# A change to a kernel

A Trainium2 kernel in raw Bass. Each change is traced through the code before it is run; then its result is given, and at the end why.

## The inputs

From the reference program:

~~~python
kernel_name = 'mk_xattn_ffn_d1_seqx_r8_5ba744'
~~~

The reference program's inputs, by name, type and shape:

~~~text
x: float32 [16, 256, 128]
ctx_768: float32 [16, 1601, 96]
L0_xattn_Wq: float32 [128, 1024]
L0_xattn_Wk: float32 [96, 1024]
L0_xattn_Wv: float32 [96, 1024]
L0_xattn_Wo: float32 [1024, 128]
L0_xattn_bo: float32 [128]
L0_ffn_router_weight: float32 [32, 128]
L0_ffn_router_bias: float32 [32]
L0_ffn_gate_w: float32 [32, 64, 128]
L0_ffn_up_w: float32 [32, 64, 128]
L0_ffn_down_w: float32 [32, 128, 64]
L0_ffn_shared_gate_w: float32 [128, 128]
L0_ffn_shared_up_w: float32 [128, 128]
L0_ffn_shared_down_w: float32 [128, 128]
~~~

## The kernel

This version passes the check below. Parts that the changes do not touch are left out, as marked.

~~~python
from contextlib import ExitStack
import concourse.bass as bass
from concourse import mybir
ALU = mybir.AluOpType
ACT = mybir.ActivationFunctionType
AX = mybir.AxisListType
F32 = mybir.dt.float32
F32R = mybir.dt.float32r
I32 = mybir.dt.int32
P = 128
BANK = 512
TOP_K, N_EGROUP, TOPK_EGROUP, ROUTE_SCALE = 4, 4, 2, 2.5
EPS = 1e-5
BIG = 1e30
def xattn_moe(nc, x, ctx, Wq, Wk, Wv, Wo, bo, router_w, router_b, gate_w, up_w, down_w,
              sh_gate_w, sh_up_w, sh_down_w, out):
    B, NQ, D = x.shape
    _, NC, DC = ctx.shape
    INNER = Wq.shape[1]
    DH = 64
    H = INNER // DH
    E, EI, _ = gate_w.shape
    SCALE = float(DH) ** -0.5
    assert D == P and NQ == 2 * P and H == 16 and EI * 2 == P and sh_gate_w.shape[0] == P
    GH = 4
    GQ = GH * NQ
    NGB = H // GH
    NG = B * NGB
    FULL = NC // P
    TAIL = NC - FULL * P
    S = FULL + 1
    QT = 4
    SPAD = NGB * QT
    MAXW = 402
    DOUBLES = 4 * MAXW - NC
    NM = 4 * (GQ // P)
    T = B * NQ // P
    NCH = T // 4
    NP = E // 2 + 1
    YW = D + 1
    OW = DC + 1
    stack = ExitStack()
    with stack:
        def sb(where, name, shape, dt=F32):
            return where.enter_context(nc.sbuf_tensor(name, shape, dt))
        def sem(name):
            return stack.enter_context(nc.semaphore(name))
        x1 = sb(stack, "x1", [P, T + 2, D])
# ... lines 49 to 59 left out
        xnT = sb(att, "xnT", [P, (B + 1) * NQ])
        A_all = sb(att, "A_all", [P, H, DC])
        B_all = sb(att, "B_all", [OW, H, YW])
        A_stage = sb(att, "A_stage", [P, GH, DC])
        nat = sb(att, "nat", [P, 2, SPAD, DC])
        c_stage = sb(att, "c_stage", [P, QT, DC])
        cT_hi = sb(att, "cT_hi", [OW, 2, SPAD * P], F32R)
        cT_lo = sb(att, "cT_lo", [DC, 2, SPAD * P], F32R)
        v_hi = sb(att, "v_hi", [P, 2, SPAD, OW], F32R)
        v_lo = sb(att, "v_lo", [P, 2, SPAD, OW], F32R)
# ... lines 70 to 76 left out
        with ExitStack() as early:
# ... lines 78 to 80 left out
            Wo_sb = sb(early, "Wo_sb", [P, INNER // P, D])
            WT = sb(early, "WT", [P, 2, 3, P])
        p_full = sb(att, "p_full", [P, 2, GQ])
        p_hi = sb(att, "p_hi", [P, 4, GQ], F32R)
        p_lo = sb(att, "p_lo", [P, 4, GQ], F32R)
# ... lines 86 to 98 left out
        before = sb(moe, "before", [P, N_EGROUP, N_EGROUP])
# ... lines 100 to 121 left out
        h_lo = sb(moe, "h_lo", [P, 3, BANK], F32R)
        yT = sb(moe, "yT", [P, BANK])
        st = stack.enter_context(nc.psum_tensor("st", [P, 2, 2, BANK], F32))
        op = stack.enter_context(nc.psum_tensor("op", [P, 2, BANK], F32))
        side = stack.enter_context(nc.psum_tensor("side", [P, 2, BANK], F32))
        s_x = sem("x_landed")
        s_w = sem("attn_weights_landed")
        s_nat = [sem("context_landed_even"), sem("context_landed_odd")]
        s_id = sem("identity_ready")
        s_set = sem("buffers_preset")
        s_link = sem("vector_step_done")
        s_plink = sem("pool_step_done")
        s_var = sem("variances_ready")
        s_std = sem("deviations_ready")
        s_xn = sem("tokens_normalised")
        s_xt = sem("tokens_turned")
        s_xT = sem("turned_tokens_kept")
        s_wt = sem("weights_turned")
        s_wT = sem("turned_weights_kept")
        s_ab = sem("weight_products_made")
        s_abk = sem("weight_products_kept")
# ... lines 143 to 145 left out
        s_drain = sem("side_job_used")
        s_ch = sem("context_hi_kept")
        s_v = sem("values_split")
        s_qh = sem("queries_hi_kept")
        s_mc = sem("maxima_combined")
        s_ml = sem("maxima_row_landed")
        s_qk = sem("scores_made")
        s_ex = sem("probabilities_made")
        s_lo = sem("probabilities_lo_kept")
        s_pv = sem("output_accumulated")
        s_oe = sem("output_kept")
        s_mr = sem("router_landed")
        s_mw = sem("moe_weights_landed")
        s_mp = sem("moe_constants_ready")
        s_kt = sem("moe_weights_turned")
        s_kh = sem("moe_weights_hi_kept")
        s_kd = sem("moe_weights_kept")
        s_lg = sem("router_logits_made")
        s_ls = sem("router_exponentials_kept")
# ... lines 165 to 179 left out
        s_hl = sem("hidden_lo_kept")
        s_dn = sem("hidden_projected")
        s_yk = sem("turned_output_kept")
        s_yt = sem("output_turned_back")
        s_fin = sem("chunk_finished")
        s_out = sem("chunk_stored")
        x_tok = x.rearrange("b (q p) d -> p (b q) d", p=P)
        out_tok = out.rearrange("b (q p) d -> p (b q) d", p=P)
        both = lambda t: t.rearrange("p a b -> p (a b)")
        SLOTS = {2: ("MM", "MM"), 3: ("MM", "MM"), 4: ("MC", "MM"), 5: ("MM", "MM"), 6: ("MM", "MM"),
                 7: ("MM", "MY"), 8: ("MM", "MY"), 9: ("MM", "MY"), 10: ("MM", "MMY"), 11: ("", "T"),
                 12: ("", "QQ")}
        order = "".join(a + b for a, b in SLOTS.values())
        job_at = {kind: [j for j, o in enumerate(order) if o == kind] for kind in "MCYTQ"}
        assert len(job_at["M"]) == NM
        J_Q, J_C, J_M, J_T, J_Y = job_at["Q"], job_at["C"][0], job_at["M"], job_at["T"][0], job_at["Y"]
        JOBS = len(order)
        J0_Q, J0_M, J0_T, J0_Q1 = NGB, NGB + 2, NGB + 2 + NM, NGB + 3 + NM
        JOBS0 = J0_Q1 + 2
        assert JOBS % 2 == 0
        def bank0(j):
            return side[:, j % 2, :]
        def bank(j):
            return side[:, (JOBS0 + j) % 2, :]
        a_ps, b_ps = (side[:, 1, :], op[:, 1, :]), (op[:, 0, :], st[:, 0, 1, :])
        w_banks = (op[:, 0, :], op[:, 1, :], side[:, 1, :])
        turned = (side[:, 0, :], st[:, 1, 0, :])
        def rows(s):
            return P if s < FULL else TAIL
        def slot(s):
            return s % 3 if s < S - 1 else 3
        def groups(eng, body, before=None, peel=0):
            with eng.Fori(0, B // 2) as bb:
                for par in range(2):
                    if before:
                        before(eng.snap(bb * 2 + par), bb, par)
                    with eng.Fori(0, NGB - peel) as i:
                        body(eng.snap(bb * (2 * NGB) + (par * NGB) + i), bb * 2 + par, i, par)
                    for i in range(NGB - peel, NGB):
                        body(eng.snap(bb * (2 * NGB) + (par * NGB + i)), bb * 2 + par, i, par)
        wturns = [(lo, min(lo + 4, 3 * NP)) for lo in range(0, 3 * NP, 4)]
        def pieces(lo, hi, gate_up, down):
            cut = min(max(2 * NP, lo), hi)
            if cut > lo:
                yield gate_up[:, :, :, :].rearrange("p a b c -> p (a b) c")[:, lo:cut, :], slice(0, cut - lo)
            if hi > cut:
                yield down[:, cut - 2 * NP:hi - 2 * NP, :], slice(cut - lo, hi - lo)
        def pieces_kept(j):
            return sum(1 if lo >= 2 * NP or hi <= 2 * NP else 2 for lo, hi in wturns[:j + 1])
        def chunks(eng, body):
            body(0, 0, True)
            with eng.Fori(1, NCH) as c:
                body(c, eng.snap(c * NP), False)
        def after_attention(eng):
            eng.wait_ge(s_drain, JOBS0 + JOBS * NG + GH)
            eng.wait_ge(s_v, NG + NGB)
            eng.wait_ge(s_As, NG + 2)
            eng.wait_ge(s_ml, 16 * NG + 16)
            for par in range(2):
                eng.wait_ge(s_nat[par], 48 * (B // 2 + 1))
        block = stack.enter_context(nc.Block())
        @block.sync
        def _(sp):
            sp.dma_start(x1[:, 2:T + 2, :], x_tok).then_inc(s_x, 16)
            def load_context(batch, par):
                src = ctx[batch, 0:FULL * P, :].rearrange("(p t) d -> p t d", t=FULL)
                sp.dma_start(nat[:, par, 0:FULL, :], src).then_inc(s_nat[par], 16)
                sp.dma_start(nat[0:TAIL, par, FULL, :], ctx[batch, FULL * P:NC, :]).then_inc(s_nat[par], 16)
                sp.dma_start(nat[TAIL:TAIL + DOUBLES, par, FULL, :],
                             ctx[batch, 0:DOUBLES, :]).then_inc(s_nat[par], 16)
            sp.wait_ge(s_set, 1)
            load_context(0, 0)
            sp.dma_start(Wq_sb[:, :], Wq).then_inc(s_w, 16)
            sp.dma_start(Wk_sb[:, :], Wk).then_inc(s_w, 16)
            sp.dma_start(Wv_sb[:, :], Wv).then_inc(s_w, 16)
            sp.dma_start(Wo_sb[:, :, :], Wo.rearrange("(c p) n -> p c n", p=P)).then_inc(s_w, 16)
            sp.dma_start(bo_rows[:, :], bo.rearrange("(a d) -> a d", a=1).to_broadcast([P, D])).then_inc(s_w, 16)
            load_context(1, 1)
            def send_max_row(used, slot):
                sp.wait_ge(s_drain, used)
                sp.dma_start(qT_hi[DC:OW, slot, :].bitcast(F32).rearrange("o (a b) -> o a b", b=P),
                             m_row[:, :].bitcast(F32)).then_inc(s_ml, 16)
            send_max_row(J0_T + 1, 0)
            def before(b, bb, par):
                sp.wait_ge(s_v, b * NGB + NGB)
                sp.wait_ge(s_cs, b * NGB + NGB)
                load_context((bb * 2 + (par + 2)) % B, par)
            def body(G, b, i, par):
                send_max_row(G * JOBS + (JOBS0 + J_T + 1), (i + 1) % 2)
            groups(sp, body, before)
            after_attention(sp)
            sp.dma_start(rw_nat[:, :], router_w).then_inc(s_mr, 16)
            sp.dma_start(rb_rows[:, :], router_b.rearrange("(a e) -> a e", a=1).to_broadcast([P, E])).then_inc(s_mr, 16)
            for k, (w, shared) in enumerate(((gate_w, sh_gate_w), (up_w, sh_up_w))):
                for two in range(2):
                    src = w.rearrange("(c t) i h -> t i c h", t=2)[two]
                    sp.dma_start(w_nat[two * EI:(two + 1) * EI, k, 0:NP - 1, :], src).then_inc(s_mw, 16)
                sp.dma_start(w_nat[:, k, NP - 1, :], shared).then_inc(s_mw, 16)
            sp.dma_start(w_nat[:, 2, 0:NP - 1, :].rearrange("p c (t i) -> p (c t) i", t=2),
                         down_w.rearrange("e h i -> h e i")).then_inc(s_mw, 16)
            sp.dma_start(w_nat[:, 2, NP - 1, :], sh_down_w).then_inc(s_mw, 16)
            with sp.Fori(0, NCH) as c:
                sp.wait_ge(s_fin, c + 2)
                sp.dma_start(out_tok[:, bass.ds(c * 4, 4), :], x1[:, bass.ds(c * 4 + 2, 4), :]).then_inc(s_out, 16)
            sp.wait_ge(s_out, 16 * NCH)
        @block.gpsimd
        def _(pool):
            steps = [0]
            def link(ins):
                steps[0] += 1
                ins.then_inc(s_plink, 1)
                pool.wait_ge(s_plink, steps[0])
            link(pool.memset(ident[:, :], 0.0))
            pool.affine_select(out=ident[:, :], in_=ident[:, :], compare_op=ALU.not_equal, fill=1.0,
                               base=0, pattern=[[-1, P]], channel_multiplier=1).then_inc(s_id, 1)
            pool.wait_ge(s_id, 1)
            def stage_A(g):
                pool.tensor_copy(A_stage[:, :, :], A_all[:, bass.ds(g * GH, GH), :]).then_inc(s_As, 1)
            def stage_context(i, par):
                pool.tensor_copy(c_stage[:, :, :], nat[:, par, bass.ds(i * QT, QT), :]).then_inc(s_cs, 1)
            def split_values(count, i, par):
                tiles = bass.ds(i * QT, QT)
                pool.tensor_copy(v_hi[:, par, tiles, 0:DC], nat[:, par, tiles, :]).then_inc(s_vh, 1)
                pool.wait_ge(s_vh, count + 1)
                pool.tensor_tensor(v_lo[:, par, tiles, 0:DC], nat[:, par, tiles, :],
                                   v_hi[:, par, tiles, 0:DC].bitcast(F32), ALU.subtract).then_inc(s_v, 1)
            pool.wait_ge(s_nat[0], 48)
            for i in range(NGB):
# ... lines 308 to 310 left out
            for i in range(NGB):
                split_values(i, i, 0)
            pool.wait_ge(s_abk, H // 2)
            stage_A(0)
            pool.wait_ge(s_w, 80)
# ... lines 316 to 319 left out
            pool.wait_ge(s_fill, J0_Q + 2)
            stage_A(1)
            def body(G, b, i, par):
                pool.wait_ge(s_fill, G * JOBS + JOBS0)
                pool.wait_ge(s_nat[1 - par], (b // 2) * 48 + 48 * (par + 1))
                stage_context(i, 1 - par)
                stage_A((i + 2) % NGB)
                pool.wait_ge(s_oe, G + 1)
                split_values(G + NGB, i, 1 - par)
            groups(pool, body)
            after_attention(pool)
            pool.memset(score[:, T:T + 4, :], 0.0).then_inc(s_mp, 1)
            pool.memset(choice[:, :, E:E + TOP_K], -BIG).then_inc(s_mp, 1)
            pool.memset(w_cat[:, :, 2 * E:P], 0.0).then_inc(s_mp, 1)
            link(pool.memset(before[:, :, :], 0.0))
            for a in range(1, N_EGROUP):
                pool.memset(before[:, a, 0:a], 1.0).then_inc(s_mp, 1)
            link(pool.memset(sel_plain[:, :, :], 0.0))
            pick = sel_plain[:, :, :].rearrange("p c (t i) -> p c t i", t=2)
# ... lines 339 to 344 left out
            with pool.Fori(0, NCH) as c:
                n = pool.snap(c * NP)
                for q in range(NP):
                    pool.wait_ge(s_hh, n + (q + 1))
                    pool.tensor_tensor(h_lo[:, q % 3, :], hid[:, q % 3, :], h_hi[:, q % 3, :].bitcast(F32),
                                       ALU.subtract).then_inc(s_hl, 1)
        @block.tensor
        def _(pe):
# ... lines 353 to 356 left out
            def turn_tokens(k, u, base):
                pe.wait_ge(s_xn, k * 4 + (base + u + 1))
                pe.wait_ge(s_xT, k * 4 + (base + u + 1))
                for t in range(4):
                    mm = pe.transpose(st[:, u % 2, u // 2, t * P:(t + 1) * P], xn[:, u % 2, t, :], ident[:, :])
                mm.then_inc(s_xt, 1)
            def turn_context(where, count):
                pe.wait_ge(s_cs, count)
                for t in range(QT):
                    mm = pe.transpose(where[0:DC, t * P:(t + 1) * P], c_stage[:, t, :], ident[:, :])
                mm.then_inc(s_fill, 1)
            def bank_free0(j):
                pe.wait_ge(s_drain, j - 1)
            for i in range(NGB):
                if i >= 2:
                    bank_free0(i)
                turn_context(bank0(i), i + 1)
            pe.wait_ge(s_w, 80)
            pe.wait_ge(s_drain, NGB)
            def turn_weights(c):
                if c >= 2:
                    pe.wait_ge(s_wT, c - 1)
                cols, o = slice(c * P, (c + 1) * P), turned[c % 2]
                pe.transpose(o[:, 0:P], Wq_sb[:, cols], ident[:, :])
                pe.transpose(o[:, P:P + DC], Wk_sb[:, cols], ident[0:DC, 0:DC])
                pe.transpose(o[:, 2 * P:2 * P + DC], Wv_sb[:, cols], ident[0:DC, 0:DC]).then_inc(s_wt, 1)
            turn_weights(0)
            for c in range(H // 2):
                if c + 1 < H // 2:
                    turn_weights(c + 1)
                pe.wait_ge(s_wT, c + 1)
                if c:
                    pe.wait_ge(s_abk, c)
                for j in range(2):
                    r = slice(j * DH, (j + 1) * DH)
                    pe.matmul(a_ps[j][:, 0:DC], WT[r, c % 2, 0, :], WT[r, c % 2, 1, 0:DC], start=True, stop=True)
                    mm = pe.matmul(b_ps[j][0:DC, 0:P], WT[r, c % 2, 2, 0:DC], Wo_sb[r, c, :], start=True, stop=True)
                mm.then_inc(s_ab, 1)
            pe.wait_ge(s_abk, H // 2)
            with pe.Fori(0, NCH // 4) as k:
                for u in range(4):
                    turn_tokens(k, u, 0)
            def project_queries(where, k, batch):
                for h in range(2):
                    mm = pe.matmul(where[0:DC, h * NQ:(h + 1) * NQ], A_stage[:, 2 * k + h, :],
                                   xnT[:, bass.ds(batch * NQ, NQ)], start=True, stop=True)
                mm.then_inc(s_fill, 1)
            def max_scores(where, k, par):
                tile, part = k % (NM // 4), k // (NM // 4)
                pe.matmul(where[:, 0:MAXW], qT_max[:, tile * P:(tile + 1) * P],
                          cT_hi[0:DC, par, part * MAXW:(part + 1) * MAXW],
                          start=True, stop=True).then_inc(s_fill, 1)
            def turn_maxima(where, g):
                pe.wait_ge(s_mc, g + 1)
                pe.transpose(where[0:NM // 4, 0:P], m_neg[:, :], ident[:, :]).then_inc(s_fill, 1)
            pe.wait_ge(s_set, 9)
            pe.wait_ge(s_xT, NCH + 4)
            pe.wait_ge(s_As, 1)
            for k in range(2):
                bank_free0(J0_Q + k)
                project_queries(bank0(J0_Q + k), k, 0)
            pe.wait_ge(s_qh, 4)
            for k in range(NM):
                bank_free0(J0_M + k)
                max_scores(bank0(J0_M + k), k, 0)
            bank_free0(J0_T)
            turn_maxima(bank0(J0_T), 0)
            pe.wait_ge(s_As, 2)
            for k in range(2):
                bank_free0(J0_Q1 + k)
                project_queries(bank0(J0_Q1 + k), k, 0)
            def scores(s, i, par):
                m = rows(s)
                keys = slice(s * P, s * P + m)
                for j in range(2):
                    cols = slice(j * BANK, (j + 1) * BANK)
                    o = st[0:m, s % 2, j, :]
                    pe.matmul(o, cT_hi[:, par, keys], qT_hi[:, i % 2, cols], start=True, stop=False)
                    pe.matmul(o, cT_hi[0:DC, par, keys], qT_lo[:, i % 2, cols], start=False, stop=False)
                    mm = pe.matmul(o, cT_lo[:, par, keys], qT_hi[0:DC, i % 2, cols], start=False, stop=True)
                mm.then_inc(s_qk, 1)
            def weigh(s, par):
                m = rows(s)
                for j in range(2):
                    cols = slice(j * BANK, (j + 1) * BANK)
                    o = op[0:OW, j, :]
                    pe.matmul(o, v_hi[0:m, par, s, :], p_hi[0:m, slot(s), cols], start=(s == 0), stop=False)
                    pe.matmul(o, v_hi[0:m, par, s, :], p_lo[0:m, slot(s), cols], start=False, stop=False)
                    mm = pe.matmul(o, v_lo[0:m, par, s, :], p_hi[0:m, slot(s), cols], start=False,
                                   stop=(s == S - 1))
                mm.then_inc(s_pv, 1)
            def project_head(where, h, g):
                for q in range(2):
                    at = h * NQ + q * P
                    mm = pe.matmul(where[:, q * YW:(q + 1) * YW], oT[:, at:at + P],
                                   B_all[:, g * GH + h, :], start=True, stop=True)
                mm.then_inc(s_fill, 1)
            def body(G, b, i, par):
                n = pe.snap(G * S)
                jobs = pe.snap(G * JOBS + JOBS0)
                def bank_free(j):
                    pe.wait_ge(s_drain, jobs + (j - 1))
                def qk(s):
                    pe.wait_ge(s_ex, n + (s - 1))
                    scores(s, i, par)
                def pv(s):
                    if s == 0:
                        pe.wait_ge(s_v, b * NGB + NGB)
                        pe.wait_ge(s_oe, G + 1)
                    pe.wait_ge(s_lo, n + (s + 2))
                    weigh(s, par)
                next_par = (par + (i + 1) // NGB) % 2
                made = dict.fromkeys("MCYTQ", 0)
                def side_jobs(kinds):
                    for kind in kinds:
                        k = made[kind]
                        j = job_at[kind][k]
                        made[kind] += 1
                        pe.wait_ge(s_drain, jobs + (j - 1))
                        if kind == "M":
                            if k == 0:
                                pe.wait_ge(s_qh, G * 4 + 8)
                            max_scores(bank(j), k, next_par)
                        elif kind == "C":
                            turn_context(bank(j), G + (NGB + 1))
                        elif kind == "Y":
                            project_head(bank(j), k, (i + (NGB - 1)) % NGB)
                        elif kind == "T":
                            turn_maxima(bank(j), G + 1)
                        else:
                            if k == 0:
                                pe.wait_ge(s_As, G + 3)
                            project_queries(bank(j), k, b + (i + 2) // NGB)
# ... lines 490 to 495 left out
                pe.wait_ge(s_ml, G * 16 + 32)
                pe.wait_ge(s_ex, n + S)
                scores(0, (i + 1) % 2, next_par)
                pv(S - 1)
# ... lines 500 to 505 left out
            for h in range(GH):
                pe.wait_ge(s_drain, JOBS0 + JOBS * NG + h - 1)
                project_head(bank(h), h, NGB - 1)
            after_attention(pe)
            pe.wait_ge(s_mr, 32)
            pe.transpose(side[:, 0, 0:E], rw_nat[:, :], ident[0:E, 0:E]).then_inc(s_kt, 1)
            def route_logits(k, u):
                pe.wait_ge(s_x2f, k * 8 + (2 * u + 2))
                pe.wait_ge(s_ls, k * 4 + (u + 1))
                for t in range(4):
                    mm = pe.matmul(side[:, 0, t * E:(t + 1) * E], x2T_f[:, u % 2, t * P:(t + 1) * P],
                                   rwT[:, :], start=True, stop=True)
                mm.then_inc(s_lg, 1)
            with pe.Fori(0, NCH // 4) as k:
                for u in range(4):
# ... lines 521 to 536 left out
            def three(o, hi_w, lo_w, hi_x, lo_x, start=True, stop=True):
                pe.matmul(o, hi_w, hi_x, start=start, stop=False)
                pe.matmul(o, hi_w, lo_x, start=False, stop=False)
                return pe.matmul(o, lo_w, hi_x, start=False, stop=stop)
            def down(n, q):
                w = (q - 1) % NP
                pe.wait_ge(s_hl, n + (q + 1))
                three(op[:, 0, :], d_hi[:, w, :], d_lo[:, w, :], h_hi[:, q % 3, :], h_lo[:, q % 3, :],
                      start=(q == 0), stop=(q == NP - 1)).then_inc(s_dn, 1)
            def turn_output(c):
                pe.wait_ge(s_yk, c + 1)
                for t in range(4):
                    mm = pe.transpose(op[:, 1, t * P:(t + 1) * P], yT[:, t * P:(t + 1) * P], ident[:, :])
                mm.then_inc(s_yt, 1)
            def body(c, n, first):
# ... lines 552 to 555 left out
                for t in range(4):
                    mm = pe.transpose(op[:, 1, t * P:(t + 1) * P], w_cat[:, t, :], ident[:, :])
                mm.then_inc(s_wf, 1)
                for q in range(NP):
                    w = (q - 1) % NP
# ... lines 561 to 572 left out
                    if q:
# ... lines 574 to 577 left out
                        mm = pe.matmul(rep_ps[:, q % 2, :], sel[:, w, :], wT[:, chunk], start=True, stop=True)
                    mm.then_inc(s_up, 1)
                    if q >= 2:
                        if q == 2 and not first:
# ... lines 582 to 592 left out
        def _(act):
            act.sem_inc(s_xT, 4)
            act.sem_inc(s_ls, 1)
            def context_hi(where, i, par):
                act.activation(cT_hi[0:DC, par, bass.ds(i * BANK, BANK)], where[0:DC, :],
                               ACT.Copy).then_inc(s_ch, 1)
            def queries_hi(where, k, slot):
                cols = slice(k * BANK, (k + 1) * BANK)
                act.activation(qT_max[:, cols], where[0:DC, :], ACT.Copy).then_inc(s_qh, 1)
                act.activation(qT_hi[0:DC, slot, cols], where[0:DC, :], ACT.Copy).then_inc(s_qh, 1)
            act.wait_ge(s_set, 9)
            for i in range(NGB):
                act.wait_ge(s_fill, i + 1)
                context_hi(bank0(i), i, 0)
            for c in range(H // 2):
                act.wait_ge(s_wt, c + 1)
                if c >= 2:
                    act.wait_ge(s_ab, c - 1)
                o = turned[c % 2]
                act.activation(WT[:, c % 2, 0, :], o[:, 0:P], ACT.Copy)
                act.activation(WT[:, c % 2, 1:3, 0:DC], o[:, P:3 * P].rearrange("p (a b) -> p a b", b=P)[:, :, 0:DC],
                               ACT.Copy).then_inc(s_wT, 1)
            act.wait_ge(s_var, 1)
            act.activation(std[:, :], var[:, :], ACT.Sqrt).then_inc(s_std, 1)
            with act.Fori(0, NCH // 4) as k:
                for u in range(4):
                    act.wait_ge(s_xt, k * 4 + (u + 3))
                    act.activation(xnT[:, bass.ds(k * (4 * BANK) + u * BANK, BANK)], st[:, u % 2, u // 2, :],
                                   ACT.Copy).then_inc(s_xT, 1)
            for k in range(2):
                act.wait_ge(s_fill, J0_Q + k + 1)
                queries_hi(bank0(J0_Q + k), k, 0)
            for k in range(2):
                act.wait_ge(s_fill, J0_Q1 + k + 1)
                queries_hi(bank0(J0_Q1 + k), k, 1)
            act.wait_ge(s_set, 10)
            act.preload_act_table(ACT.Exp)
            def keep_output(steps):
                act.wait_ge(s_pv, steps + 1)
                act.activation(oT[:, :], both(op[0:OW]), ACT.Copy).then_inc(s_oe, 1)
            def body(G, b, i, par):
                n = act.snap(G * S)
                jobs = act.snap(G * JOBS + JOBS0)
                def exp(s):
                    m = rows(s)
                    act.wait_ge(s_qk, n + (s + 1))
                    if s != 1:
                        act.wait_ge(s_lo, n + (max(s - 2, -1) + 2))
                    act.activation(p_full[0:m, s % 2, :], both(st[0:m, s % 2]), ACT.Exp, scale=SCALE)
                    if 3 <= s < S - 1:
                        act.wait_ge(s_pv, n + (s - 1))
                    act.activation(p_hi[0:m, slot(s), :], both(st[0:m, s % 2]), ACT.Exp,
                                   scale=SCALE).then_inc(s_ex, 1)
                exp(0)
                keep_output(n)
                for s in range(1, S):
                    exp(s)
# ... lines 650 to 663 left out
            def keep_exponentials(k, u):
                act.wait_ge(s_lg, k * 4 + (u + 3))
                act.activation(score[:, bass.ds(k * 16 + u * 4, 4), :],
                               side[:, 0, 0:4 * E].rearrange("p (a b) -> p a b", b=E),
                               ACT.Exp, scale=-1.0).then_inc(s_ls, 1)
            with act.Fori(0, NCH // 4) as k:
                for u in range(4):
                    act.wait_ge(s_xt, k * 4 + (NCH + u + 3))
                    act.wait_ge(s_lg, k * 4 + (u + 1))
                    where = st[:, u % 2, u // 2, :]
                    act.activation(x2T_f[:, u % 2, :], where, ACT.Copy).then_inc(s_x2f, 1)
                    act.activation(x2T_hi[:, bass.ds(k * (4 * BANK) + u * BANK, BANK)], where,
                                   ACT.Copy).then_inc(s_x2f, 1)
                    if u:
                        keep_exponentials(k, u - 1)
                keep_exponentials(k, 3)
            for j, (lo, hi) in enumerate(wturns):
                act.wait_ge(s_kt, j + 2)
                src = w_banks[j % 3].rearrange("p (a b) -> p a b", b=P)
                for place, cols in pieces(lo, hi, gu_hi, d_hi):
                    act.activation(place, src[:, cols, :], ACT.Copy).then_inc(s_kh, 1)
            act.preload_act_table(ACT.Silu)
            def hidden_hi(n, q, used):
                act.wait_ge(s_hd, n + (q + 1))
                if used is not None:
                    act.wait_ge(s_dn, used)
                act.activation(h_hi[:, q % 3, :], hid[:, q % 3, :], ACT.Copy).then_inc(s_hh, 1)
            def keep_output_T(c):
                act.wait_ge(s_dn, c * NP + NP)
                act.activation(yT[:, :], op[:, 0, :], ACT.Copy).then_inc(s_yk, 1)
            def body(c, n, first):
                act.wait_ge(s_wf, c + 1)
                act.activation(wT[:, bass.ds(c * BANK, BANK)], op[:, 1, :], ACT.Copy).then_inc(s_wk, 1)
                for q in range(NP):
                    if q == 2 and not first:
# ... lines 699 to 702 left out
                    elif q == 0 and not first:
                        act.wait_ge(s_hd, n)
                    act.activation(act_g[:, q % 2, :], st[:, 0, q % 2, :], ACT.Silu).then_inc(s_si, 1)
                    if q == 0:
                        if not first:
                            hidden_hi(n - NP, NP - 1, n - NP + (NP - 3))
                    elif q >= 4:
                        hidden_hi(n, q - 1, n + (q - 3))
                    else:
                        hidden_hi(n, q - 1, None if first else n + min(q - 2, 0))
            chunks(act, body)
            hidden_hi((NCH - 1) * NP, NP - 1, NCH * NP - 3)
            keep_output_T(NCH - 1)
        @block.vector
        def _(dve):
            dve.sem_inc(s_lo, 1)
            dve.sem_inc(s_fin, 1)
            steps = [0]
            turns = [0]
            def link(ins):
                steps[0] += 1
                ins.then_inc(s_link, 1)
                dve.wait_ge(s_link, turns[0] + steps[0])
            def tile_stats(tile):
                dve.bn_stats(stats[:, tile, :], x1[:, tile + 2, :]).then_inc(s_st, 1)
            def layernorm_stats(stats_made):
                dve.wait_ge(s_st, stats_made)
                me, m2e, mo, m2o = (stats[:, :, j] for j in (1, 2, 4, 5))
                link(dve.tensor_tensor(mean[:, :], me, mo, ALU.add))
                link(dve.tensor_scalar(mean[:, :], mean[:, :], 0.5, None, ALU.mult))
                link(dve.tensor_tensor(dif[:, :], me, mo, ALU.subtract))
                link(dve.tensor_tensor(dif[:, :], dif[:, :], dif[:, :], ALU.mult))
                link(dve.tensor_tensor(var[:, :], m2e, m2o, ALU.add))
                link(dve.tensor_scalar(var[:, :], var[:, :], 1.0 / D, EPS, ALU.mult, ALU.add))
                dve.scalar_tensor_tensor(var[:, :], dif[:, :], 0.25, var[:, :], ALU.mult,
                                         ALU.add).then_inc(s_var, 1)
            def reciprocal_deviations(count):
                dve.wait_ge(s_std, count)
                link(dve.reciprocal(rstd[:, :], std[:, :]))
            def normalise(k, u, base):
                dve.wait_ge(s_xt, k * 4 + (base + u + 1))
                for t in range(4):
                    tile = k * 16 + (u * 4 + t)
                    ins = dve.tensor_scalar(xn[:, u % 2, t, :], x1[:, tile + 2, :], mean[:, bass.ds(tile, 1)],
                                            rstd[:, bass.ds(tile, 1)], ALU.subtract, ALU.mult)
                ins.then_inc(s_xn, 1)
            for k, (ap, value) in enumerate((
                    (nat[:, :, :, :], 0.0), (B_all[DC:OW, :, :], 0.0), (cT_hi[DC:OW, :, :].bitcast(F32), 1.0),
                    (v_hi[:, :, :, DC:OW].bitcast(F32), 1.0), (v_lo[:, :, :, DC:OW].bitcast(F32), 0.0),
                    (xnT[:, B * NQ:(B + 1) * NQ], 0.0),
                    (x1[:, 0:2, :], 0.0), (B_all[0:DC, :, D:YW], 0.0))):
                dve.memset(ap, value).then_inc(s_set, 1)
            dve.wait_ge(s_set, 2)
            dve.memset(B_all[DC:OW, :, D:YW], 1.0).then_inc(s_set, 1)
            def context_lo(where, count, i, par):
                dve.wait_ge(s_ch, count)
                cols = bass.ds(i * BANK, BANK)
                dve.tensor_tensor(cT_lo[:, par, cols], where[0:DC, :],
                                  cT_hi[0:DC, par, cols].bitcast(F32), ALU.subtract).then_inc(s_drain, 1)
            dve.wait_ge(s_x, 16)
            with dve.Fori(0, T // 8) as t:
                for u in range(8):
                    tile_stats(dve.snap(t * 8 + u))
            for i in range(NGB):
                context_lo(bank0(i), i + 1, i, 0)
            layernorm_stats(T)
            for c in range(H // 2):
                if c == 0:
                    dve.wait_ge(s_set, 9)
                dve.wait_ge(s_ab, c + 1)
                for j in range(2):
                    dve.tensor_copy(A_all[:, 2 * c + j, :], a_ps[j][:, 0:DC])
                    ins = dve.tensor_copy(B_all[0:DC, 2 * c + j, 0:D], b_ps[j][0:DC, 0:P])
                ins.then_inc(s_abk, 1)
            dve.wait_ge(s_abk, H // 2)
            dve.memset(op[0:OW, :, :], 1.0).then_inc(s_set, 1)
            reciprocal_deviations(1)
            with dve.Fori(0, NCH // 4) as k:
                for u in range(4):
                    normalise(k, u, 0)
            def queries_lo(where, count, k, slot):
                dve.wait_ge(s_qh, count)
                cols = slice(k * BANK, (k + 1) * BANK)
                dve.tensor_tensor(qT_lo[:, slot, cols], where[0:DC, :],
                                  qT_max[:, cols].bitcast(F32), ALU.subtract).then_inc(s_drain, 1)
            def reduce_max(where, filled, k):
                dve.wait_ge(s_fill, filled)
                k = k % (NM // 4) * 4 + k // (NM // 4)
                dve.tensor_reduce(m_part[:, k:k + 1], where[:, 0:MAXW], AX.X, ALU.max).then_inc(s_drain, 1)
            def combine_max(reduced):
                dve.wait_ge(s_drain, reduced)
                dve.tensor_reduce(m_neg[:, :], m_part[:, :].rearrange("p (a b) -> p a b", b=4), AX.X,
                                  ALU.max, negate=True).then_inc(s_mc, 1)
            def keep_max_rows(where, filled):
                dve.wait_ge(s_fill, filled)
                dve.tensor_copy(m_row[:, :], where[0:NM // 4, 0:P]).then_inc(s_drain, 1)
            def add_head(where, filled, count, batch1):
                dve.wait_ge(s_fill, filled)
                ys = where[:, 0:2 * YW].rearrange("p (q y) -> p q y", q=2)
                dve.reciprocal(recip[:, :].rearrange("p (q y) -> p q y", q=2), ys[:, :, D:YW]).then_inc(s_rc, 1)
                dve.wait_ge(s_rc, count)
                for q in range(2):
                    tile = batch1 * 2 + q
                    ins = dve.scalar_tensor_tensor(x1[:, tile, :], ys[:, q, 0:D], recip[:, q:q + 1],
                                                   x1[:, tile, :], ALU.mult, ALU.add)
                ins.then_inc(s_drain, 1)
            for k in range(2):
                queries_lo(bank0(J0_Q + k), 2 * k + 2, k, 0)
            for k in range(NM):
                reduce_max(bank0(J0_M + k), J0_M + k + 1, k)
            combine_max(J0_M + NM)
            keep_max_rows(bank0(J0_T), J0_T + 1)
            for k in range(2):
                queries_lo(bank0(J0_Q1 + k), 2 * k + 6, k, 1)
            def body(G, b, i, par):
                n = dve.snap(G * S)
                jobs = dve.snap(G * JOBS + JOBS0)
                batch1 = b + (i + (NGB - 1)) // NGB
                def lo(s):
                    m = rows(s)
                    dve.wait_ge(s_ex, n + (s + 1))
                    dve.tensor_tensor(p_lo[0:m, slot(s), :], p_full[0:m, s % 2, :],
                                      p_hi[0:m, slot(s), :].bitcast(F32), ALU.subtract).then_inc(s_lo, 1)
                made = dict.fromkeys("MCYTQ", 0)
                def side_jobs(kinds):
                    for kind in kinds:
                        k = made[kind]
                        j = job_at[kind][k]
                        made[kind] += 1
                        filled = jobs + (j + 1)
                        if kind == "M":
                            reduce_max(bank(j), filled, k)
                            if k == NM - 1:
                                combine_max(filled)
                        elif kind == "C":
                            context_lo(bank(j), G + (NGB + 1), i, 1 - par)
                        elif kind == "Y":
                            dve.wait_ge(s_drain, jobs + j)
                            add_head(bank(j), filled, G * GH + (k + 1), batch1)
                        elif kind == "T":
                            dve.wait_ge(s_ml, G * 16 + 16)
                            keep_max_rows(bank(j), filled)
                        else:
                            queries_lo(bank(j), G * 4 + (10 + 2 * k), k, i % 2)
# ... lines 847 to 852 left out
            def before_batch(b, bb, par):
                for u in range(2):
                    tile_stats(dve.snap((b + (B - 2)) % B * 2 + u))
            dve.wait_ge(s_bo, 1)
            groups(dve, body, before_batch)
            for h in range(GH):
                dve.wait_ge(s_drain, JOBS0 + JOBS * NG + h)
                add_head(bank(h), JOBS0 + JOBS * NG + h + 1, NG * GH + h + 1, B)
            dve.wait_ge(s_drain, JOBS0 + JOBS * NG + GH)
            for tile in range(T - 4, T):
                tile_stats(tile)
# ... lines 864 to 866 left out
            def tokens_lo(k, u):
                dve.wait_ge(s_x2f, k * 8 + (2 * u + 2))
                cols = bass.ds(k * (4 * BANK) + u * BANK, BANK)
                dve.tensor_tensor(x2T_lo[:, cols], st[:, u % 2, u // 2, :], x2T_hi[:, cols].bitcast(F32),
                                  ALU.subtract).then_inc(s_xT, 1)
            with dve.Fori(0, NCH // 4) as k:
                for u in range(4):
# ... lines 874 to 880 left out
            def wait_here():
                dve.memset(spare[:, :], 0.0)
            def route_scores(sc):
                link(dve.tensor_scalar(ra[:, :, :], sc, 1.0, None, ALU.add))
                link(dve.reciprocal(sigmoid[:, :, :], ra[:, :, :]))
                link(dve.tensor_tensor(choice[:, :, 0:E], sigmoid[:, :, :], exp(rb_rows[:, :]), ALU.add))
                wait_here()
            def route_largest():
                for t in range(4):
                    for g in range(N_EGROUP):
                        ins = dve.max(top8[:, t * N_EGROUP + g, :],
                                      choice[:, t, g * (E // N_EGROUP):(g + 1) * (E // N_EGROUP)])
                link(ins)
                flat = g_sum[:, :, :].rearrange("p t g -> p (t g)")
                link(dve.tensor_tensor(flat, top8[:, :, 0], top8[:, :, 1], ALU.add))
# ... lines 896 to 921 left out
            def route_weights():
                link(dve.tensor_tensor(ra[:, :, :], struck[:, :, 0:E], choice[:, :, 0:E], ALU.not_equal))
                link(dve.tensor_tensor(ra[:, :, :], sigmoid[:, :, :], ra[:, :, :], ALU.mult))
                link(dve.tensor_reduce(r1[:, :], ra[:, :, :], AX.X, ALU.add))
                link(dve.tensor_scalar(r1[:, :], r1[:, :], 1e-20, None, ALU.add))
                link(dve.reciprocal(r1[:, :], r1[:, :]))
                link(dve.scalar_tensor_tensor(ra[:, :, :], ra[:, :, :], ROUTE_SCALE, tok(r1[:, :]), ALU.mult, ALU.mult))
            def keep_weights(turned_before):
                link(dve.tensor_copy(w_r[:, :, :], ra[:, :, :]))
                if turned_before is not None:
                    dve.wait_ge(s_wf, turned_before)
                dve.tensor_copy(w_cat[:, :, 0:E], w_r[:, :, :].bitcast(F32))
                dve.tensor_tensor(w_cat[:, :, E:2 * E], ra[:, :, :], w_r[:, :, :].bitcast(F32),
                                  ALU.subtract).then_inc(s_rt, 1)
# ... lines 936 to 953 left out
            def add_output(c):
                dve.wait_ge(s_yt, c + 1)
                tiles = bass.ds(c * 4 + 2, 4)
                dve.tensor_tensor(x1[:, tiles, :], op[:, 1, :].rearrange("p (a b) -> p a b", b=P),
                                  x1[:, tiles, :], ALU.add).then_inc(s_fin, 1)
# ... lines 959 to 997 left out
_INS = ['x', 'ctx_768', 'L0_xattn_Wq', 'L0_xattn_Wk', 'L0_xattn_Wv', 'L0_xattn_Wo', 'L0_xattn_bo',
        'L0_ffn_router_weight', 'L0_ffn_router_bias', 'L0_ffn_gate_w', 'L0_ffn_up_w', 'L0_ffn_down_w',
        'L0_ffn_shared_gate_w', 'L0_ffn_shared_up_w', 'L0_ffn_shared_down_w']
def kernel(**inputs):
# ... lines 1002 to 1006 left out
    for name in _INS:
        a = np.ascontiguousarray(inputs[name])
        arrays[f"in_{name}"] = a
        args.append(nc.dram_tensor(f"in_{name}", a.shape, mybir.dt.from_np(a.dtype), kind="ExternalInput").ap())
    out = nc.dram_tensor("out_x", inputs["x"].shape, F32, kind="ExternalOutput").ap()
# ... lines 1012 to 1015 left out
~~~

## The check

Each version is built for the chip and then run in the instruction-level simulator with its race detector on. The run must end, and the outputs must be finite and agree with the reference within bounds. A version can fail by a data race, a semaphore race, a deadlock, NaN or inf, wrong values, a read of memory that it has not written, or a refusal by the build. The simulator fills memory that was never written with NaN and refuses most reads of bytes that still belong to an earlier tile. The race detector takes semaphore waits and drains, with what follows from them, as order. Queue order serves between TensorE's matmuls and transposes, except in the row-tile case below; on another engine it does not order a compute instruction's write after an earlier compute instruction's read, whatever the distance. It also counts as data races, when nothing orders them, two engines on one PSUM bank and 32-partition quadrant, reads included; two matmuls from different row tiles of one tiling mode into one bank and quadrant; and two Pool instructions in which different Q7 cores both read or both write the same 16 partitions, the cores being counted from each operand's start partition. A wait on an engine's compute instruction covers its earlier compute instructions. Most reads of SBUF or PSUM bytes last written under another tensor's name are refused, padding included.

## Change 1, to the kernel above

~~~diff
--- before.py
+++ after.py
@@ -128,7 +128,8 @@
         s_w = sem("attn_weights_landed")
         s_nat = [sem("context_landed_even"), sem("context_landed_odd")]
         s_id = sem("identity_ready")
-        s_set = sem("buffers_preset")
+        s_set = sem("padding_preset")
+        s_pset = sem("constants_preset")
         s_link = sem("vector_step_done")
         s_plink = sem("pool_step_done")
         s_var = sem("variances_ready")
@@ -152,6 +153,7 @@
         s_qk = sem("scores_made")
         s_ex = sem("probabilities_made")
         s_lo = sem("probabilities_lo_kept")
+        s_lo_pool = sem("probabilities_lo_kept_by_pool")
         s_pv = sem("output_accumulated")
         s_oe = sem("output_kept")
         s_mr = sem("router_landed")
@@ -186,8 +188,8 @@
         x_tok = x.rearrange("b (q p) d -> p (b q) d", p=P)
         out_tok = out.rearrange("b (q p) d -> p (b q) d", p=P)
         both = lambda t: t.rearrange("p a b -> p (a b)")
-        SLOTS = {2: ("MM", "MM"), 3: ("MM", "MM"), 4: ("MC", "MM"), 5: ("MM", "MM"), 6: ("MM", "MM"),
-                 7: ("MM", "MY"), 8: ("MM", "MY"), 9: ("MM", "MY"), 10: ("MM", "MMY"), 11: ("", "T"),
+        SLOTS = {2: ("MM", "MM"), 3: ("MM", "MM"), 4: ("MC", "MM"), 5: ("MM", "MM"), 6: ("MM", "MY"),
+                 7: ("MM", "MM"), 8: ("MM", "MY"), 9: ("MM", "MM"), 10: ("MM", "MY"), 11: ("", "YT"),
                  12: ("", "QQ")}
         order = "".join(a + b for a, b in SLOTS.values())
         job_at = {kind: [j for j, o in enumerate(order) if o == kind] for kind in "MCYTQ"}
@@ -201,11 +203,22 @@
             return side[:, j % 2, :]
         def bank(j):
             return side[:, (JOBS0 + j) % 2, :]
-        a_ps, b_ps = (side[:, 1, :], op[:, 1, :]), (op[:, 0, :], st[:, 0, 1, :])
+        ab_ps = ((side[:, 1, :], op[:, 1, :]), (op[:, 0, :], st[:, 0, 1, :]))
+        max_ps = (side[:, 0, :], side[:, 1, :], op[:, 0, :], op[:, 1, :])
         w_banks = (op[:, 0, :], op[:, 1, :], side[:, 1, :])
         turned = (side[:, 0, :], st[:, 1, 0, :])
         def rows(s):
             return P if s < FULL else TAIL
+        POOL_STEPS = (3, 5, 7, 9)
+        DVE_STEPS = tuple(s for s in range(S) if s not in POOL_STEPS)
+        def wait_rest(eng, G, s):
+            mine, sem = (POOL_STEPS, s_lo_pool) if s in POOL_STEPS else (DVE_STEPS, s_lo)
+            eng.wait_ge(sem, G * len(mine) + (mine.index(s) + 2))
+        def split_rest(eng, s):
+            m = rows(s)
+            eng.tensor_tensor(p_lo[0:m, slot(s), :], p_full[0:m, s % 2, :],
+                              p_hi[0:m, slot(s), :].bitcast(F32),
+                              ALU.subtract).then_inc(s_lo_pool if s in POOL_STEPS else s_lo, 1)
         def slot(s):
             return s % 3 if s < S - 1 else 3
         def groups(eng, body, before=None, peel=0):
@@ -293,6 +306,13 @@
             pool.affine_select(out=ident[:, :], in_=ident[:, :], compare_op=ALU.not_equal, fill=1.0,
                                base=0, pattern=[[-1, P]], channel_multiplier=1).then_inc(s_id, 1)
             pool.wait_ge(s_id, 1)
+            for k, (ap, value) in enumerate((
+                    (cT_hi[DC:OW, :, :].bitcast(F32), 1.0), (B_all[DC:OW, :, :], 0.0), (B_all[0:DC, :, D:YW], 0.0),
+                    (B_all[DC:OW, :, D:YW], 1.0), (v_hi[:, :, :, DC:OW].bitcast(F32), 1.0),
+                    (v_lo[:, :, :, DC:OW].bitcast(F32), 0.0), (xnT[:, B * NQ:(B + 1) * NQ], 0.0),
+                    (x1[:, 0:2, :], 0.0))):
+                pool.memset(ap, value).then_inc(s_pset, 1)
+                pool.wait_ge(s_pset, k + 1)
             def stage_A(g):
                 pool.tensor_copy(A_stage[:, :, :], A_all[:, bass.ds(g * GH, GH), :]).then_inc(s_As, 1)
             def stage_context(i, par):
@@ -326,6 +346,10 @@
                 stage_A((i + 2) % NGB)
                 pool.wait_ge(s_oe, G + 1)
                 split_values(G + NGB, i, 1 - par)
+                n = pool.snap(G * S)
+                for s in POOL_STEPS:
+                    pool.wait_ge(s_ex, n + (s + 1))
+                    split_rest(pool, s)
             groups(pool, body)
             after_attention(pool)
             pool.memset(score[:, T:T + 4, :], 0.0).then_inc(s_mp, 1)
@@ -385,12 +409,12 @@
                 if c + 1 < H // 2:
                     turn_weights(c + 1)
                 pe.wait_ge(s_wT, c + 1)
-                if c:
-                    pe.wait_ge(s_abk, c)
+                if c >= 2:
+                    pe.wait_ge(s_abk, c - 1)
                 for j in range(2):
                     r = slice(j * DH, (j + 1) * DH)
-                    pe.matmul(a_ps[j][:, 0:DC], WT[r, c % 2, 0, :], WT[r, c % 2, 1, 0:DC], start=True, stop=True)
-                    mm = pe.matmul(b_ps[j][0:DC, 0:P], WT[r, c % 2, 2, 0:DC], Wo_sb[r, c, :], start=True, stop=True)
+                    pe.matmul(ab_ps[c % 2][j][:, 0:DC], WT[r, c % 2, 0, :], WT[r, c % 2, 1, 0:DC], start=True, stop=True)
+                    mm = pe.matmul(ab_ps[c % 2][j][0:DC, P:2 * P], WT[r, c % 2, 2, 0:DC], Wo_sb[r, c, :], start=True, stop=True)
                 mm.then_inc(s_ab, 1)
             pe.wait_ge(s_abk, H // 2)
             with pe.Fori(0, NCH // 4) as k:
@@ -409,7 +433,7 @@
             def turn_maxima(where, g):
                 pe.wait_ge(s_mc, g + 1)
                 pe.transpose(where[0:NM // 4, 0:P], m_neg[:, :], ident[:, :]).then_inc(s_fill, 1)
-            pe.wait_ge(s_set, 9)
+            pe.wait_ge(s_pset, 8)
             pe.wait_ge(s_xT, NCH + 4)
             pe.wait_ge(s_As, 1)
             for k in range(2):
@@ -417,9 +441,9 @@
                 project_queries(bank0(J0_Q + k), k, 0)
             pe.wait_ge(s_qh, 4)
             for k in range(NM):
-                bank_free0(J0_M + k)
-                max_scores(bank0(J0_M + k), k, 0)
-            bank_free0(J0_T)
+                pe.wait_ge(s_drain, J0_M + max(k - 3, 0))
+                max_scores(max_ps[k % 4], k, 0)
+            pe.wait_ge(s_drain, J0_T)
             turn_maxima(bank0(J0_T), 0)
             pe.wait_ge(s_As, 2)
             for k in range(2):
@@ -463,7 +487,7 @@
                     if s == 0:
                         pe.wait_ge(s_v, b * NGB + NGB)
                         pe.wait_ge(s_oe, G + 1)
-                    pe.wait_ge(s_lo, n + (s + 2))
+                    wait_rest(pe, G, s)
                     weigh(s, par)
                 next_par = (par + (i + 1) // NGB) % 2
                 made = dict.fromkeys("MCYTQ", 0)
@@ -600,11 +624,11 @@
                 cols = slice(k * BANK, (k + 1) * BANK)
                 act.activation(qT_max[:, cols], where[0:DC, :], ACT.Copy).then_inc(s_qh, 1)
                 act.activation(qT_hi[0:DC, slot, cols], where[0:DC, :], ACT.Copy).then_inc(s_qh, 1)
-            act.wait_ge(s_set, 9)
+            act.wait_ge(s_pset, 8)
             for i in range(NGB):
                 act.wait_ge(s_fill, i + 1)
                 context_hi(bank0(i), i, 0)
-            for c in range(H // 2):
+            def keep_turned_weights(c):
                 act.wait_ge(s_wt, c + 1)
                 if c >= 2:
                     act.wait_ge(s_ab, c - 1)
@@ -612,6 +636,15 @@
                 act.activation(WT[:, c % 2, 0, :], o[:, 0:P], ACT.Copy)
                 act.activation(WT[:, c % 2, 1:3, 0:DC], o[:, P:3 * P].rearrange("p (a b) -> p a b", b=P)[:, :, 0:DC],
                                ACT.Copy).then_inc(s_wT, 1)
+            keep_turned_weights(0)
+            for c in range(H // 2):
+                if c + 1 < H // 2:
+                    keep_turned_weights(c + 1)
+                act.wait_ge(s_ab, c + 1)
+                for j in range(2):
+                    act.activation(A_all[:, 2 * c + j, :], ab_ps[c % 2][j][:, 0:DC], ACT.Copy)
+                    ins = act.activation(B_all[0:DC, 2 * c + j, 0:D], ab_ps[c % 2][j][0:DC, P:2 * P], ACT.Copy)
+                ins.then_inc(s_abk, 1)
             act.wait_ge(s_var, 1)
             act.activation(std[:, :], var[:, :], ACT.Sqrt).then_inc(s_std, 1)
             with act.Fori(0, NCH // 4) as k:
@@ -625,7 +658,7 @@
             for k in range(2):
                 act.wait_ge(s_fill, J0_Q1 + k + 1)
                 queries_hi(bank0(J0_Q1 + k), k, 1)
-            act.wait_ge(s_set, 10)
+            act.wait_ge(s_set, 2)
             act.preload_act_table(ACT.Exp)
             def keep_output(steps):
                 act.wait_ge(s_pv, steps + 1)
@@ -636,8 +669,10 @@
                 def exp(s):
                     m = rows(s)
                     act.wait_ge(s_qk, n + (s + 1))
-                    if s != 1:
-                        act.wait_ge(s_lo, n + (max(s - 2, -1) + 2))
+                    if s >= 2:
+                        wait_rest(act, G, s - 2)
+                    elif s == 0:
+                        act.wait_ge(s_lo, G * len(DVE_STEPS) + 1)
                     act.activation(p_full[0:m, s % 2, :], both(st[0:m, s % 2]), ACT.Exp, scale=SCALE)
                     if 3 <= s < S - 1:
                         act.wait_ge(s_pv, n + (s - 1))
@@ -716,6 +751,7 @@
         @block.vector
         def _(dve):
             dve.sem_inc(s_lo, 1)
+            dve.sem_inc(s_lo_pool, 1)
             dve.sem_inc(s_fin, 1)
             steps = [0]
             turns = [0]
@@ -746,36 +782,19 @@
                     ins = dve.tensor_scalar(xn[:, u % 2, t, :], x1[:, tile + 2, :], mean[:, bass.ds(tile, 1)],
                                             rstd[:, bass.ds(tile, 1)], ALU.subtract, ALU.mult)
                 ins.then_inc(s_xn, 1)
-            for k, (ap, value) in enumerate((
-                    (nat[:, :, :, :], 0.0), (B_all[DC:OW, :, :], 0.0), (cT_hi[DC:OW, :, :].bitcast(F32), 1.0),
-                    (v_hi[:, :, :, DC:OW].bitcast(F32), 1.0), (v_lo[:, :, :, DC:OW].bitcast(F32), 0.0),
-                    (xnT[:, B * NQ:(B + 1) * NQ], 0.0),
-                    (x1[:, 0:2, :], 0.0), (B_all[0:DC, :, D:YW], 0.0))):
-                dve.memset(ap, value).then_inc(s_set, 1)
-            dve.wait_ge(s_set, 2)
-            dve.memset(B_all[DC:OW, :, D:YW], 1.0).then_inc(s_set, 1)
+            dve.memset(nat[:, :, :, :], 0.0).then_inc(s_set, 1)
             def context_lo(where, count, i, par):
                 dve.wait_ge(s_ch, count)
                 cols = bass.ds(i * BANK, BANK)
                 dve.tensor_tensor(cT_lo[:, par, cols], where[0:DC, :],
                                   cT_hi[0:DC, par, cols].bitcast(F32), ALU.subtract).then_inc(s_drain, 1)
+            for i in range(NGB):
+                context_lo(bank0(i), i + 1, i, 0)
             dve.wait_ge(s_x, 16)
             with dve.Fori(0, T // 8) as t:
                 for u in range(8):
                     tile_stats(dve.snap(t * 8 + u))
-            for i in range(NGB):
-                context_lo(bank0(i), i + 1, i, 0)
             layernorm_stats(T)
-            for c in range(H // 2):
-                if c == 0:
-                    dve.wait_ge(s_set, 9)
-                dve.wait_ge(s_ab, c + 1)
-                for j in range(2):
-                    dve.tensor_copy(A_all[:, 2 * c + j, :], a_ps[j][:, 0:DC])
-                    ins = dve.tensor_copy(B_all[0:DC, 2 * c + j, 0:D], b_ps[j][0:DC, 0:P])
-                ins.then_inc(s_abk, 1)
-            dve.wait_ge(s_abk, H // 2)
-            dve.memset(op[0:OW, :, :], 1.0).then_inc(s_set, 1)
             reciprocal_deviations(1)
             with dve.Fori(0, NCH // 4) as k:
                 for u in range(4):
@@ -809,8 +828,9 @@
             for k in range(2):
                 queries_lo(bank0(J0_Q + k), 2 * k + 2, k, 0)
             for k in range(NM):
-                reduce_max(bank0(J0_M + k), J0_M + k + 1, k)
+                reduce_max(max_ps[k % 4], J0_M + k + 1, k)
             combine_max(J0_M + NM)
+            dve.memset(op[0:OW, :, :], 1.0).then_inc(s_set, 1)
             keep_max_rows(bank0(J0_T), J0_T + 1)
             for k in range(2):
                 queries_lo(bank0(J0_Q1 + k), 2 * k + 6, k, 1)
@@ -819,10 +839,9 @@
                 jobs = dve.snap(G * JOBS + JOBS0)
                 batch1 = b + (i + (NGB - 1)) // NGB
                 def lo(s):
-                    m = rows(s)
-                    dve.wait_ge(s_ex, n + (s + 1))
-                    dve.tensor_tensor(p_lo[0:m, slot(s), :], p_full[0:m, s % 2, :],
-                                      p_hi[0:m, slot(s), :].bitcast(F32), ALU.subtract).then_inc(s_lo, 1)
+                    if s in DVE_STEPS:
+                        dve.wait_ge(s_ex, n + (s + 1))
+                        split_rest(dve, s)
                 made = dict.fromkeys("MCYTQ", 0)
                 def side_jobs(kinds):
                     for kind in kinds:
~~~

### Trace

1. Diff in order.
- Semaphores: `s_set` narrowed, `s_pset` and `s_lo_pool` new.
- `SLOTS` reordered (side jobs M, Y, T).
- `ab_ps` pairs and four-bank `max_ps`; `POOL_STEPS`, `wait_rest`, `split_rest`.
- Pool: eight memsets at start, and four `p_lo` splits per group.
- PE: `s_abk` wait loosened, new banks, new max-score waits, `s_pset` waits, `wait_rest`.
- ACT: copies into `A_all`/`B_all`, new waits in `exp`.
- DVE: memsets and product copies removed, `context_lo` before the stats, `op` memset moved.

2. Memset order. Each Pool memset is followed by `pool.wait_ge(s_pset, k + 1)`, so `B_all[DC:OW, :, D:YW]`=1.0 lands after the row's 0.0, and no two Pool writes overlap in time across cores. `ident` was closed by `s_id`. Destinations are all SBUF. ACT and PE both wait `s_pset` 8. Does DVE's `add_head` on `x1[:, 0:2]` have an order? DVE first waits `s_fill` values of PE work issued after PE's `s_pset` wait, so yes. `nat` keeps its DVE memset, SP waits `s_set` 1, and Pool reads `nat` only after the DMA's 48. Final `s_set` is 2, which ACT waits for.

3. Product loop. c=0: PE turns 0 and 1, waits `s_wT` 1, multiplies into side1 and op1, `s_ab`=1. ACT keeps 0 and 1 (`s_wT`=2), waits `s_ab` 1, copies, `s_abk`=1. c=1: PE turns 2 (`s_wT`>=1), writes op0 and st[0,1]. c=2: turns 3 (`s_wT`>=2), then needs `s_wT` 3 and `s_abk` 1. ACT's `keep_turned_weights(2)` needs `s_ab` 1, met. c=7: PE needs `s_abk` 6, ACT has copied c=5 by then; ACT ends at 8. No cycle. WT slot reuse is covered by `s_ab` >= c-1.

4. Do the two matmuls in one bank clash? For fixed j both use rows `j*DH`, so each bank sees one row tile; j=0 and j=1 have different banks. Columns 0:64 and 128:256 are disjoint. The second start=True clears bits, not data, per the Trainium skill on PSUM, and neither group accumulates further. ACT reads the pair of c while PE writes the other pair or the turned banks side0/st[1,0]. PE's reuse at c+2 waits `s_abk` c+1. side1 was drained from the context by `s_drain` NGB. ACT may read PSUM and write SBUF. `stage_A(0)` waits `s_abk` 8, whose increment on ACT's last copy covers earlier ones.

5. Max scores. NGB=4, NM=32, so J0_M=6, J0_T=38, J0_Q1=39, JOBS0=41. k=0..3 wait `s_drain` 6: four contexts plus two queries, both side banks free; op0/op1 were freed by `s_abk` 8. k=4 waits 7, which is reduce 0 on the same bank; k=31 waits 34, which is reduce 27. DVE waits fill 7+k. T waits 38, all reduces. Q1 jobs 39 and 40 wait 38 and 39, with side1 and side0: the row copy from side0 is counted at 39. The earlier row-64 products in op1 are separated by `s_abk` from these row-0 matmuls.

6. Moved `op` memset: is it a write after unordered DVE reads? `combine_max(J0_M + NM)` makes DVE wait `s_drain` 38 first, after every reduction, and each reduction waited for its matmul. ACT's `keep_output` read follows `s_set` 2, and PE's first `weigh` follows `s_oe` 1. Closed.

7. Side jobs. M counts by slot: 4,4,3,4,3,4,3,4,3=32. Y positions 19,27,35,36; C at 9, T at 37, Q at 38,39; total 40, even. J_T is the old value 37. Consecutive Ys: PE fills 36 after `s_drain` jobs+35; DVE waits jobs+36 before `recip` and `x1` are reused. The last M at 34 is followed by `combine_max(jobs+35)`. Does Y in slot 11 read `oT` before the next `keep_output` overwrites it? That write waits on `s_pv` n+1, which the printed `pv(S - 1)` satisfies, issued after those jobs on PE. The loop placing slot 11 is partly left out, but the printed tail follows it.

8. Split counts. SLOTS reaching 12 gives S=13; DVE_STEPS is 0,1,2,4,6,8,10,11,12, nine; Pool has four. `s_lo` starts at 1: step 0 of G needs 9G+2, step 12 needs 9G+10. `s_lo_pool` starts at 1: step 3 needs 4G+2, step 9 4G+5. Both are exact. Can DVE's initial `sem_inc(s_lo_pool, 1)` mix with Pool's increments? Pool's first follows `s_ex`, which depends on DVE work issued after that increment; ordered.

9. Buffer reuse. exp(5) rewrites `p_full[1]` after Pool step 3; exp(11) waits for step 9. exp(0) waits `s_lo` 9G+1, covering steps 10, 11 and 12 of the former group; exp(1) rewrites `p_full[1]`, last read by step 11 (covered there) and step 9 (covered by exp(11)). `p_lo` slot s%3: exp(s) waits `s_pv` n+s-1, meaning step s-3 weighed, before `s_ex` releases the splitter. At s=0..2 the slots of steps 9..11 were weighed before the PE scores(0) that `s_qk` n+1 counts; `pv(9)` itself waited for Pool. Slot 3 is used by DVE only, a group apart.

10. Pool split legality and blocking. It is fp32 SBUF subtraction into an F32R tile starting at partition 0, the form `v_lo` already has; no PSUM. Pool's waits on others ahead of it are the previous group's fills, context landed, and `s_oe` G+1. `s_oe` comes after exp(0), which needs no Pool split of this group. SP's reload for batch b=1 waits `s_v` 8, made in G=3, and Pool needs that load only at G=8. No cycle. `s_cs` G+5 and `s_As` G+3 are posted before the splits.

11. End. `after_attention` has no `s_lo_pool` wait, yet its final `s_drain` follows PE jobs issued after weighing step 9, which waited for Pool's last split. So the MoE buffers over `p_lo` are safe.

12. DVE reorder. `context_lo` needs only `s_ch`; stats need only `s_x`. Hidden Pool lines 316 to 319 may touch `x1`; they are not shown and not guessed at. Removing DVE's `s_abk` wait leaves `normalise` touching `xn` and `x1`, neither touched by the product loop.

13. Weighing: no fault found. The riskiest access is Pool's read of `p_full[1]` at step 9 against later exponentials, closed by `wait_rest(act, G, s - 2)` at s=11; next is the `op` memset, closed by `combine_max`'s wait. The forecast is a pass, with residual doubt in left-out lines.

Verdict before the run: it passes the check (chance of passing: 88 in 100).

### Result

The version passed the check.

## Why change 1 passed

A near version failed with a data race:

~~~text
RaceCondition: Serialization hazard (Pool instruction with Q7 core 0 writing SBUF partitions 96-111 then Pool instruction with Q7 core 6 writing SBUF partitions 96-111): the earlier instruction is Pool instruction #9 and engine Pool is only synchronized with Pool instructions through #7 when the current instruction issues; two Q7 cores both reading, or both writing, the same 16 SBUF partitions at the same time can corrupt data and hang the Pool engine (seen on trn2 hardware). Make the Pool engine wait for the earlier instruction's completion before it issues the current one.
Earlier instruction:
[cut]
~~~

From that version to this one (the hunks that bear on the fault; 3 others are left out):

~~~diff
--- before.py
+++ after.py
@@ -307,12 +307,11 @@
                                base=0, pattern=[[-1, P]], channel_multiplier=1).then_inc(s_id, 1)
             pool.wait_ge(s_id, 1)
-            for ap, value in ((cT_hi[DC:OW, :, :].bitcast(F32), 1.0), (B_all[DC:OW, :, :], 0.0),
-                              (v_hi[:, :, :, DC:OW].bitcast(F32), 1.0), (v_lo[:, :, :, DC:OW].bitcast(F32), 0.0),
-                              (xnT[:, B * NQ:(B + 1) * NQ], 0.0), (x1[:, 0:2, :], 0.0)):
+            for k, (ap, value) in enumerate((
+                    (cT_hi[DC:OW, :, :].bitcast(F32), 1.0), (B_all[DC:OW, :, :], 0.0), (B_all[0:DC, :, D:YW], 0.0),
+                    (B_all[DC:OW, :, D:YW], 1.0), (v_hi[:, :, :, DC:OW].bitcast(F32), 1.0),
+                    (v_lo[:, :, :, DC:OW].bitcast(F32), 0.0), (xnT[:, B * NQ:(B + 1) * NQ], 0.0),
+                    (x1[:, 0:2, :], 0.0))):
                 pool.memset(ap, value).then_inc(s_pset, 1)
-            pool.wait_ge(s_pset, 2)
-            pool.memset(B_all[:, :, D:YW], 0.0).then_inc(s_pset, 1)
-            pool.wait_ge(s_pset, 7)
-            pool.memset(B_all[DC:OW, :, D:YW], 1.0).then_inc(s_pset, 1)
+                pool.wait_ge(s_pset, k + 1)
             def stage_A(g):
                 pool.tensor_copy(A_stage[:, :, :], A_all[:, bass.ds(g * GH, GH), :]).then_inc(s_As, 1)
~~~

The easiest place to break was the start of the Pool block, where the constants that DVE used to preset are now Pool memsets from different start partitions. `cT_hi[DC:OW, ...]` and `B_all[DC:OW, ...]` start at DC. `v_hi`, `v_lo`, `xnT` and `x1` start at 0.

The deciding rule comes from the message and the stated check. Two Q7 cores must not both write the same 16 partitions at once, and cores are counted from the operand's start. The GPSIMD page adds that consecutive Pool instructions are no barrier between cores.

The near version issued its first six memsets with no wait between them. Its message has core 0 writing 96-111 and then core 6 writing 96-111, so the earlier operand starts at 96 and the later at 0, which makes DC 96. The operands are cut; the pair is likely `B_all[DC:OW, :, :]`, then `v_hi[:, :, :, DC:OW]`.

Here `pool.wait_ge(s_pset, k + 1)` follows every memset, so each has completed before the next issues, and the eighth before the later copies. The same waits put the 0.0 in `B_all[DC:OW, :, :]` before the 1.0 in its last column. In the earlier passing kernel these writes were DVE memsets, so no Q7 cores took part.

On a chip. No chip run of this version is shown, and a pass in the simulator leaves that open.

The trace in hindsight. Step 2 decided it: with a wait after each memset, "no two Pool writes overlap in time across cores". It did not work out the start partitions that make those waits necessary.

One number is false. Step 4 says "Columns 0:64 and 128:256"; the code writes `0:DC`, and the near message puts DC at 96, so the first range is 0:96. The ranges remain disjoint.

The recounts hold: 40 jobs with Y at 19, 27, 35, 36; `s_drain` 34 at k=31; 9 and 4 split steps; `s_pset` 8.

Steps 7, 9, 11 and 12 leaned partly on left-out lines of the group bodies or of Pool; the pass settles those doubts for the simulator only.

To carry over. When presets move to Pool, list each operand's start partition and require a completion wait or an explicit drain between any two presets whose starts put different Q7 cores on the same 16 partitions, even when the buffers differ.
